# Local attention: the hi/lo split of the projection input moves to GpSimd with an eight-tile ring in `split`, and the V evacuation moves to VectorE

A Trainium2 kernel in raw Bass, reviewed for correctness before it was run.

## The reference

~~~python
import numpy as np
import jax
import jax.numpy as jnp
def _softmax(x, axis=-1):
    return jax.nn.softmax(x, axis=axis)
def _gelu(x):
    return jax.nn.gelu(x, approximate=True)
def _silu(x):
    return jax.nn.silu(x)
def _sigmoid(x):
    return jax.nn.sigmoid(x)
def _layernorm(x, axis=-1, eps=1e-05):
    m = jnp.mean(x, axis=axis, keepdims=True)
    v = jnp.var(x, axis=axis, keepdims=True)
    return (x - m) / jnp.sqrt(v + eps)
def _scatter_add(tgt, idx, src, axis=0):
    return tgt.at[idx].add(src)
def _segment_sum(src, seg, n):
    return jax.ops.segment_sum(src, seg, n)
kernel_name = 'mk_recurrent_d1_jaxref_r8_22ec8c'
def setup_inputs(seed: int=0):
    np.random.seed(seed)
    _w = jnp.asarray
    def _L0_attn_setup():
        import jax, jax.numpy as jnp
        import numpy as np
        N_HEADS = 16
        BLOCK_SIZE = 32
        def _rope(x):
            B, H, L, d = x.shape
            inv_freq = 1.0 / 10000.0 ** (jnp.arange(0, d, 2, dtype=jnp.float32) / d)
            t = jnp.arange(L, dtype=jnp.float32)[:, None] * inv_freq[None, :]
            cos, sin = (jnp.cos(t), jnp.sin(t))
            x1, x2 = (x[..., 0::2], x[..., 1::2])
            return jnp.concatenate([x1 * cos - x2 * sin, x2 * cos + x1 * sin], axis=-1)
        key = jax.random.key(seed)
        k1, k2, k3 = jax.random.split(key, 3)
        B, L, D = (2, 512, 128)
        x = jax.random.normal(k1, (B, L, D), dtype=jnp.float32)
        Wqkv = jax.random.normal(k2, (3 * D, D), dtype=jnp.float32) * 0.02
        Wout = jax.random.normal(k3, (D, D), dtype=jnp.float32) * 0.02
        return {'x': x, 'Wqkv': Wqkv, 'Wout': Wout}
    _L0_attn_in = _L0_attn_setup()
    def _L0_ffn_setup():
        import jax, jax.numpy as jnp
        import numpy as np
        DIM = 128
        DEPTH = 2
        HEADS = 8
        DIM_HEAD = 64
        WINDOW = 64
        INNER = HEADS * DIM_HEAD
        HID = int(DIM * 4 * 2 / 3)
        B, N = (2, 1024)
        QK_SCALE = 8.0
        def shift_token(t):
            t1, t2 = jnp.split(t, 2, axis=-1)
            t2 = jnp.pad(t2, ((0, 0), (1, 0), (0, 0)))[:, :-1]
            return jnp.concatenate([t1, t2], axis=-1)
        def l2norm(t):
            return t / jnp.clip(jnp.linalg.norm(t, axis=-1, keepdims=True), 1e-12)
        def rotate_half(x):
            x1, x2 = jnp.split(x, 2, axis=-1)
            return jnp.concatenate([-x2, x1], axis=-1)
        def rotary_xpos(q, k):
            n = q.shape[-2]
            half_idx = jnp.arange(0, DIM_HEAD, 2, dtype=jnp.float32)
            inv_freq = 1.0 / 10000.0 ** (half_idx / DIM_HEAD)
            t = jnp.arange(n, dtype=jnp.float32)
            freqs = t[:, None] * inv_freq[None, :]
            freqs = jnp.concatenate([freqs, freqs], axis=-1)
            base = (half_idx + 0.4 * DIM_HEAD) / (1.4 * DIM_HEAD)
            power = (t - n // 2) / float(WINDOW // 2)
            scale = base[None, :] ** power[:, None]
            scale = jnp.concatenate([scale, scale], axis=-1)
            cos, sin = (jnp.cos(freqs), jnp.sin(freqs))
            q = q * cos * scale + rotate_half(q) * sin * scale
            k = k * cos / scale + rotate_half(k) * sin / scale
            return (q, k)
        def local_attention(q, k, v):
            b, h, n, d = q.shape
            w = n // WINDOW
            bq = q.reshape(b, h, w, WINDOW, d) * QK_SCALE
            bk = k.reshape(b, h, w, WINDOW, d)
            bv = v.reshape(b, h, w, WINDOW, d)
            def look_around(t):
                p = jnp.pad(t, ((0, 0), (0, 0), (1, 0), (0, 0), (0, 0)))
                return jnp.concatenate([p[:, :, :w], p[:, :, 1:]], axis=3)
            bk, bv = (look_around(bk), look_around(bv))
            bt = jnp.arange(n).reshape(w, WINDOW)
            btp = jnp.pad(bt, ((1, 0), (0, 0)), constant_values=-1)
            btk = jnp.concatenate([btp[:w], btp[1:]], axis=1)
            sim = jnp.einsum('bhwid,bhwjd->bhwij', bq, bk)
            i = bt[:, :, None]
            j = btk[:, None, :]
            mask = (i < j) | (i > j + WINDOW) | (j == -1)
            sim = jnp.where(mask, -jnp.finfo(sim.dtype).max, sim)
            attn = jax.nn.softmax(sim, axis=-1)
            out = jnp.einsum('bhwij,bhwjd->bhwid', attn, bv)
            return out.reshape(b, h, n, d)
        def _layer(x, wqkv, qs, ksc, wo, lg, lb, w1, b1, w2, b2):
            b, n, _ = x.shape
            h = shift_token(x)
            qkv = h @ wqkv
            q, k, v = jnp.split(qkv, 3, axis=-1)
            to_heads = lambda t: t.reshape(b, n, HEADS, DIM_HEAD).transpose(0, 2, 1, 3)
            q, k, v = (to_heads(q), to_heads(k), to_heads(v))
            q = l2norm(q) * qs
            k = l2norm(k) * ksc
            q, k = rotary_xpos(q, k)
            o = local_attention(q, k, v)
            o = o.transpose(0, 2, 1, 3).reshape(b, n, INNER)
            x = x + o @ wo
            h = shift_token(x)
            mu = h.mean(-1, keepdims=True)
            var = h.var(-1, keepdims=True)
            h = (h - mu) / jnp.sqrt(var + 1e-05) * lg + lb
            h = h @ w1 + b1
            a, g = jnp.split(h, 2, axis=-1)
            h = a * jax.nn.gelu(g, approximate=False)
            x = x + h @ w2 + b2
            return x
        key = jax.random.key(seed)
        ks = jax.random.split(key, 6)
        return {'x': jax.random.normal(ks[0], (B, N, DIM), jnp.float32), 'wqkv': jax.random.normal(ks[1], (DEPTH, DIM, 3 * INNER), jnp.float32) * 0.02, 'q_scale': jnp.ones((DEPTH, DIM_HEAD), jnp.float32), 'k_scale': jnp.ones((DEPTH, DIM_HEAD), jnp.float32), 'wo': jax.random.normal(ks[2], (DEPTH, INNER, DIM), jnp.float32) * 0.02, 'ln_g': jnp.ones((DEPTH, DIM), jnp.float32), 'ln_b': jnp.zeros((DEPTH, DIM), jnp.float32), 'w1': jax.random.normal(ks[3], (DEPTH, DIM, 2 * HID), jnp.float32) * 0.02, 'b1': jnp.zeros((DEPTH, 2 * HID), jnp.float32), 'w2': jax.random.normal(ks[4], (DEPTH, HID, DIM), jnp.float32) * 0.02, 'b2': jnp.zeros((DEPTH, DIM), jnp.float32)}
    _L0_ffn_in = _L0_ffn_setup()
    _d = {'L0_attn_x': _L0_attn_in['x'], 'L0_attn_Wqkv': _L0_attn_in['Wqkv'], 'L0_attn_Wout': _L0_attn_in['Wout'], 'L0_ffn_wqkv': _L0_ffn_in['wqkv'], 'L0_ffn_q_scale': _L0_ffn_in['q_scale'], 'L0_ffn_k_scale': _L0_ffn_in['k_scale'], 'L0_ffn_wo': _L0_ffn_in['wo'], 'L0_ffn_ln_g': _L0_ffn_in['ln_g'], 'L0_ffn_ln_b': _L0_ffn_in['ln_b'], 'L0_ffn_w1': _L0_ffn_in['w1'], 'L0_ffn_b1': _L0_ffn_in['b1'], 'L0_ffn_w2': _L0_ffn_in['w2'], 'L0_ffn_b2': _L0_ffn_in['b2']}
    _x0 = _d['L0_attn_x']
    _d['L0_attn_x'] = jax.random.normal(jax.random.fold_in(jax.random.key(seed), 1), (4, 1024, 128), dtype=_x0.dtype)
    del _x0
    return _d
def reference(L0_attn_x, L0_attn_Wqkv, L0_attn_Wout, L0_ffn_wqkv, L0_ffn_q_scale, L0_ffn_k_scale, L0_ffn_wo, L0_ffn_ln_g, L0_ffn_ln_b, L0_ffn_w1, L0_ffn_b1, L0_ffn_w2, L0_ffn_b2):
    def _L0_attn_ref(x, Wqkv, Wout):
        import jax, jax.numpy as jnp
        import numpy as np
        N_HEADS = 16
        BLOCK_SIZE = 32
        def _rope(x):
            B, H, L, d = x.shape
            inv_freq = 1.0 / 10000.0 ** (jnp.arange(0, d, 2, dtype=jnp.float32) / d)
            t = jnp.arange(L, dtype=jnp.float32)[:, None] * inv_freq[None, :]
            cos, sin = (jnp.cos(t), jnp.sin(t))
            x1, x2 = (x[..., 0::2], x[..., 1::2])
            return jnp.concatenate([x1 * cos - x2 * sin, x2 * cos + x1 * sin], axis=-1)
        H, BS = (N_HEADS, BLOCK_SIZE)
        B, L, D = x.shape
        HD = D // H
        scale = HD ** (-0.5)
        nb = L // BS
        qkv = (x @ Wqkv.T).reshape(B, L, 3, H, HD).transpose(2, 0, 3, 1, 4)
        q, k, v = (qkv[0], qkv[1], qkv[2])
        q, k = (_rope(q), _rope(k))
        qb = q.reshape(B, H, nb, BS, HD)
        kb = k.reshape(B, H, nb, BS, HD)
        vb = v.reshape(B, H, nb, BS, HD)
        att = jnp.einsum('bhnqd,bhnkd->bhnqk', qb, kb) * scale
        causal = jnp.tril(jnp.ones((BS, BS), dtype=bool))
        att = jnp.where(causal, att, jnp.finfo(att.dtype).min)
        att = jax.nn.softmax(att, axis=-1)
        out = jnp.einsum('bhnqk,bhnkd->bhnqd', att, vb)
        out = out.reshape(B, H, L, HD).transpose(0, 2, 1, 3).reshape(B, L, D)
        return out @ Wout.T
    def _L0_ffn_ref(x, wqkv, q_scale, k_scale, wo, ln_g, ln_b, w1, b1, w2, b2):
        import jax, jax.numpy as jnp
        import numpy as np
        DIM = 128
        DEPTH = 2
        HEADS = 8
        DIM_HEAD = 64
        WINDOW = 64
        INNER = HEADS * DIM_HEAD
        HID = int(DIM * 4 * 2 / 3)
        B, N = (2, 1024)
        QK_SCALE = 8.0
        def shift_token(t):
            t1, t2 = jnp.split(t, 2, axis=-1)
            t2 = jnp.pad(t2, ((0, 0), (1, 0), (0, 0)))[:, :-1]
            return jnp.concatenate([t1, t2], axis=-1)
        def l2norm(t):
            return t / jnp.clip(jnp.linalg.norm(t, axis=-1, keepdims=True), 1e-12)
        def rotate_half(x):
            x1, x2 = jnp.split(x, 2, axis=-1)
            return jnp.concatenate([-x2, x1], axis=-1)
        def rotary_xpos(q, k):
            n = q.shape[-2]
            half_idx = jnp.arange(0, DIM_HEAD, 2, dtype=jnp.float32)
            inv_freq = 1.0 / 10000.0 ** (half_idx / DIM_HEAD)
            t = jnp.arange(n, dtype=jnp.float32)
            freqs = t[:, None] * inv_freq[None, :]
            freqs = jnp.concatenate([freqs, freqs], axis=-1)
            base = (half_idx + 0.4 * DIM_HEAD) / (1.4 * DIM_HEAD)
            power = (t - n // 2) / float(WINDOW // 2)
            scale = base[None, :] ** power[:, None]
            scale = jnp.concatenate([scale, scale], axis=-1)
            cos, sin = (jnp.cos(freqs), jnp.sin(freqs))
            q = q * cos * scale + rotate_half(q) * sin * scale
            k = k * cos / scale + rotate_half(k) * sin / scale
            return (q, k)
        def local_attention(q, k, v):
            b, h, n, d = q.shape
            w = n // WINDOW
            bq = q.reshape(b, h, w, WINDOW, d) * QK_SCALE
            bk = k.reshape(b, h, w, WINDOW, d)
            bv = v.reshape(b, h, w, WINDOW, d)
            def look_around(t):
                p = jnp.pad(t, ((0, 0), (0, 0), (1, 0), (0, 0), (0, 0)))
                return jnp.concatenate([p[:, :, :w], p[:, :, 1:]], axis=3)
            bk, bv = (look_around(bk), look_around(bv))
            bt = jnp.arange(n).reshape(w, WINDOW)
            btp = jnp.pad(bt, ((1, 0), (0, 0)), constant_values=-1)
            btk = jnp.concatenate([btp[:w], btp[1:]], axis=1)
            sim = jnp.einsum('bhwid,bhwjd->bhwij', bq, bk)
            i = bt[:, :, None]
            j = btk[:, None, :]
            mask = (i < j) | (i > j + WINDOW) | (j == -1)
            sim = jnp.where(mask, -jnp.finfo(sim.dtype).max, sim)
            attn = jax.nn.softmax(sim, axis=-1)
            out = jnp.einsum('bhwij,bhwjd->bhwid', attn, bv)
            return out.reshape(b, h, n, d)
        def _layer(x, wqkv, qs, ksc, wo, lg, lb, w1, b1, w2, b2):
            b, n, _ = x.shape
            h = shift_token(x)
            qkv = h @ wqkv
            q, k, v = jnp.split(qkv, 3, axis=-1)
            to_heads = lambda t: t.reshape(b, n, HEADS, DIM_HEAD).transpose(0, 2, 1, 3)
            q, k, v = (to_heads(q), to_heads(k), to_heads(v))
            q = l2norm(q) * qs
            k = l2norm(k) * ksc
            q, k = rotary_xpos(q, k)
            o = local_attention(q, k, v)
            o = o.transpose(0, 2, 1, 3).reshape(b, n, INNER)
            x = x + o @ wo
            h = shift_token(x)
            mu = h.mean(-1, keepdims=True)
            var = h.var(-1, keepdims=True)
            h = (h - mu) / jnp.sqrt(var + 1e-05) * lg + lb
            h = h @ w1 + b1
            a, g = jnp.split(h, 2, axis=-1)
            h = a * jax.nn.gelu(g, approximate=False)
            x = x + h @ w2 + b2
            return x
        for l in range(DEPTH):
            x = _layer(x, wqkv[l], q_scale[l], k_scale[l], wo[l], ln_g[l], ln_b[l], w1[l], b1[l], w2[l], b2[l])
        return x
    x = L0_attn_x
    xn = _layernorm(x, axis=-1)
    s = _L0_attn_ref(xn, L0_attn_Wqkv, L0_attn_Wout)
    g = _silu(_L0_ffn_ref(xn, L0_ffn_wqkv, L0_ffn_q_scale, L0_ffn_k_scale, L0_ffn_wo, L0_ffn_ln_g, L0_ffn_ln_b, L0_ffn_w1, L0_ffn_b1, L0_ffn_w2, L0_ffn_b2))
    x = x + s * g
    return x
_drawn_inputs = setup_inputs
def setup_inputs(seed=0):
    import zlib
    import numpy as np
    out = dict(_drawn_inputs(seed))
    spreads = {'L0_ffn_q_scale': (1.0, 0.6),
     'L0_ffn_k_scale': (1.0, 0.6),
     'L0_ffn_ln_g': (1.0, 0.6),
     'L0_ffn_ln_b': (0.0, 0.8),
     'L0_ffn_b1': (0.0, 0.8),
     'L0_ffn_b2': (0.0, 0.8)}
    factors = {'L0_attn_Wqkv': 5.064,
     'L0_attn_Wout': 5.05,
     'L0_ffn_wqkv': 8.0,
     'L0_ffn_wo': 8.0,
     'L0_ffn_w1': 8.0,
     'L0_ffn_w2': 8.0}
    for name, (base, spread) in spreads.items():
        noise = np.random.default_rng([zlib.crc32(name.encode()), seed]).standard_normal(out[name].shape)
        drawn = base * np.exp(spread * noise) if base else spread * noise
        out[name] = jnp.asarray(drawn.astype(out[name].dtype))
    for name, factor in factors.items():
        out[name] = (out[name] * factor).astype(out[name].dtype)
    return out
~~~

## The kernel before

This version passed the check below.

Parts that the change does not touch are left out, as marked.

~~~python
from contextlib import ExitStack
import numpy as np
import concourse.bass as bass
from concourse import mybir
from concourse.alu_op_type import AluOpType as ALU
ACT = mybir.ActivationFunctionType
AX_X = mybir.AxisListType.X
F32 = mybir.dt.float32
F32R = mybir.dt.float32r
BF16 = mybir.dt.bfloat16
I32 = mybir.dt.int32
P = 128
BATCH, SEQ, DIM = 4, 1024, 128
TOKENS = BATCH * SEQ
TILES = TOKENS // P
TPB = SEQ // P
CHUNK = 512
CHUNKS = TOKENS // CHUNK
CPB = SEQ // CHUNK
TPC = CHUNK // P
ROW = SEQ + 1
DEPTH = 2
HEADS, HD, WIN = 8, 64, 64
INNER = HEADS * HD
HID = int(DIM * 4 * 2 / 3)
PARTS = [(c, min(P, HID - c)) for c in range(0, HID, P)]
NPART = len(PARTS)
AH, AHD, ABLK = 16, 8, 32
GROUPS, INGRP = 4, 4
BLKS = P // ABLK
VW = AHD + 1
NEG = -1e30
EPS = 1e-5
EXP_AND_LN = 6
MAGIC = float(0x5F3759DF)
# ... lines 36 to 43 left out
def build(nc, a, out):
    with ExitStack() as ctx:
        def sb(name, shape, dt=F32):
            return ctx.enter_context(nc.sbuf_tensor(name, shape, dt))
        def sem(name):
            return ctx.enter_context(nc.semaphore(name))
        X = sb("X", [P, TOKENS])
        XS = [sb(f"XS{i}", [P, BATCH * ROW]) for i in range(2)]
        D = sb("D", [P, TOKENS])
        A_OUT = sb("A_OUT", [P, TOKENS])
# ... lines 54 to 91 left out
        V = sb("V", [P, 2, INNER])
        VB = sb("VB", [P, 2, INNER])
# ... lines 94 to 118 left out
        ps = ctx.enter_context(nc.psum_tensor("ps", [P, 8, CHUNK], F32))
# ... lines 120 to 205 left out
        l_oe = sem("l_oe")
        l_y = sem("l_y")
        gate_x = sem("gate_x")
        gate_silu = sem("gate_silu")
        gate_mul = sem("gate_mul")
        gate_out = sem("gate_out")
        stored = sem("stored")
        block = ctx.enter_context(nc.Block())
        def x_before_local(L):
            return CHUNKS + L * (TILES + CHUNKS)
        def x_before_ffn(L):
            return x_before_local(L) + TILES
        N_CONST = 8
        N_FFN = 3 + NPART
        NEWTON = 12
        def rstd_before(L, j):
            return NEWTON * (3 + L * (CHUNKS - 1) + (max(j - 1, 0) if isinstance(j, int) else j - 1))
        def xs_before_local(L):
            return 32 * (CHUNKS + L * (TILES + CHUNKS))
        def xs_before_ffn(L):
            return xs_before_local(L) + 32 * TILES
        SPLITS_BEFORE_L = [L * TILES for L in range(DEPTH)]
        def shifted(xs, j, width):
            per = SEQ // width
            return xs[:, bass.ds((j // per) * ROW + (j % per) * width, width)]
        def part(t, j, width):
            return t[:, bass.ds(j * width, width)]
        def hd(ap):
            return ap.rearrange("p (h d) -> p h d", h=HEADS)
        @block.sync
        def _(sp):
            for j in range(CHUNKS):
                sp.dma_start(part(D, j, CHUNK), part(a["xT"], j, CHUNK)).then_inc(lnx_in[j // 4], 16)
            loads = [(ident[:], a["ident"]), (raw[:, 0:4 * P], a["awt"][:, 0:4 * P]), (mask_in, a["masks"]),
                     (hmask[:], a["hmask"]), (pmask[:], a["pmask"]), (arot[:], a["arot"]),
                     (awv[:], a["awt"][:, 4 * P:5 * P]), (awo[:], a["awo"])]
            for dst, src in loads:
                sp.dma_start(dst, src).then_inc(const_in, 16)
            sp.dma_start(ltab[:], a["ltab"]).then_inc(ltab_in, 16)
            def load_attn(L):
                sp.dma_start(raw[:], a["wqkv"][L]).then_inc(attn_in, 16)
                sp.dma_start(scales[:], a["scales"][L]).then_inc(attn_in, 16)
            def load_wo(L):
                sp.dma_start(wo[:], a["wo"][L].rearrange("(c p) n -> p c n", p=P)).then_inc(wo_in, 16)
            def load_ffn(L):
# ... lines 251 to 254 left out
                sp.dma_start(b1[:], a["b1"][L]).then_inc(ffn_in, 16)
            def held(value):
                return value if isinstance(value, int) else sp.snap(value)
            def copy_shifted(xs, j, width, done, copied=None):
                per = SEQ // width
                col, src, done = held((j // per) * ROW + (j % per) * width), held(j * width), held(done)
                late = held(col + 1)
                if copied is not None:
                    copied = held(copied)
                    sp.wait_ge(xs_dma, copied)
                sp.wait_ge(x_new, done)
                sp.dma_start(xs[0:64, bass.ds(col, width)], X[0:64, bass.ds(src, width)]).then_inc(xs_dma, 16)
                sp.dma_start(xs[64:P, bass.ds(late, width)], X[64:P, bass.ds(src, width)]).then_inc(xs_dma, 16)
            load_wo(0)
            load_ffn(0)
# ... lines 270 to 273 left out
            for L in range(DEPTH):
# ... lines 275 to 277 left out
                def back(n, par):
# ... lines 279 to 283 left out
                    if live(n, -3, TILES):
                        sp.wait_ge(xs_dma, copied)
                    if live(n, 0, TILES):
                        sp.wait_ge(l_tre, turned)
                        wait(sp, l_score, scored)
                        sp.dma_start(kT[:, nxt, :, 0:WIN], kT[:, par, :, P:P + WIN]).then_inc(k_prev[nxt], 16)
                        sp.wait_ge(l_ve, done)
                        sp.dma_start(VB[64:P, par, :], V[0:64, par, :]).then_inc(v_prev[par], 16)
                        wait(sp, l_o, pv1)
                        sp.dma_start(VB[0:64, nxt, :], V[64:P, par, :]).then_inc(v_prev[nxt], 16)
                    if live(n, -2, TILES):
                        copy_shifted(XS[1], n - 2, P, x_before_local(L) + n - 1)
                if L == 0:
                    sp.wait_ge(zeros_made, 2)
                    sp.wait_ge(windows_zero, 1)
                    sp.dma_start(kT[:, 0, :, 0:WIN], kT[:, 1, :, P:P + WIN]).then_inc(k_prev[0], 16)
                    sp.dma_start(VB[0:64, 0, :], V[64:P, 1, :]).then_inc(v_prev[0], 16)
                steps(0, TILES + 1, back)
                sp.wait_ge(x_new, x_before_ffn(L))
                sp.wait_ge(xs_dma, xs_before_ffn(L))
                if L + 1 < DEPTH:
                    load_wo(L + 1)
# ... lines 306 to 311 left out
            for j in range(CHUNKS):
                col, made = held(j * CHUNK), held(j + 1)
                sp.wait_ge(gate_out, made)
                sp.dma_start(out[:, bass.ds(col, CHUNK)], x_in[:, bass.ds(col, CHUNK)]).then_inc(stored, 16)
            sp.wait_ge(k_prev[0], 16 * (TILES * DEPTH // 2 + 1))
            sp.wait_ge(v_prev[0], 32 * TILES * DEPTH // 2 + 16)
            sp.wait_ge(stored, 16 * CHUNKS)
        @block.tensor
        def _(pe):
# ... lines 321 to 346 left out
            def a_project(j, par):
# ... lines 348 to 351 left out
                if live(j, 0, CHUNKS):
                    pe.wait_ge(a_split, j + 1)
                    for c in range(4):
# ... lines 355 to 358 left out
                        mm3(ps[:, c, :], awt[:, 0, c * P:(c + 1) * P], awt[:, 1, c * P:(c + 1) * P],
                            split[:, par, 0, :], split[:, par, 1, :]).then_inc(a_qk_mm, 1)
                if norm:
                    variance(4 + 2 * j, 7)
# ... lines 363 to 406 left out
                    wait(pe, a_on, n)
                    ve = vexp[:, par, :].rearrange("p (b g c) -> p b g c", b=BLKS, g=GROUPS)
                    for g in range(GROUPS):
                        for b in range(BLKS):
                            last = mm(ps[32 * b:32 * b + 32, 6, g * 4 * VW:(g + 1) * 4 * VW],
                                      pT[:, par, g * P + 32 * b:g * P + 32 * b + 32], ve[:, b, g, :])
                    last.then_inc(a_o, 1)
            steps(-1, TILES - 2, a_tile)
            def layer(L, tail):
                pe.wait_ge(wqkv_made, 1 + L)
                base = L * TILES
                def project(c, hi, lo, made):
                    mm3(ps[:, c, :], hi, lo, wqkv[:, 0, c * INNER:(c + 1) * INNER],
                        wqkv[:, 1, c * INNER:(c + 1) * INNER]).then_inc(made, 1)
                def transposed(n, par, src, ready):
                    pe.wait_ge(ready, base + n + 1)
                    for c in range(4):
                        last = turn(ps[:, 3, c * P:(c + 1) * P], src[:, par, c * P:(c + 1) * P])
                    last.then_inc(l_tr, 1)
                def local(n, par):
                    nxt = 1 - par
                    now, ahead = [(split[:, i, 0, 0:P], split[:, i, 1, 0:P]) for i in (par, nxt)]
                    if live(n, 2, TILES):
                        pe.wait_ge(l_split, base + n + 3)
                        wait(pe, l_qm, base + n + 2)
                        project(0, *now, l_qk)
                    if live(n, 0, TILES):
                        wait(pe, x_new, (x_before_local(L) + n - 2) if not isinstance(n, int) or n > 2 else 0)
                        transposed(n, par, qr, l_qr)
                    def scores():
                        if live(n, 0, TILES):
                            pe.wait_ge(l_tre, 2 * (base + n + 1))
                            pe.wait_ge(k_prev[par], 16 * ((base + n) // 2 + 1))
                            wait(pe, l_exp, 8 * (base + n))
                            first = 1 if par else live_mask(n)
                            half = [slice(64 * i, 64 * i + 64) for i in range(2)]
                            for w, grp in ((0, 0), (1, 1), (1, 0), (0, 1)):
                                kind = 1 if w else first
                                mm(ps[half[w], 4 + grp, :], ident_bf[half[grp], half[grp]],
                                   lmask[half[grp], bass.ds(kind * CHUNK, CHUNK)], True, False)
                            for s in range(4):
                                for w, grp in ((0, 0), (1, 1), (1, 0), (0, 1)):
                                    last = mm(ps[half[w], 4 + grp, s * P:(s + 1) * P],
# ... lines 450 to 480 left out
                    if live(n, 1, TILES):
                        wait(pe, l_ve, base + n + 1)
                        project(2, *ahead, l_v)
                    turned_probs(1)
# ... lines 485 to 487 left out
                    if live(n, -1, TILES):
                        wait(pe, l_oe, base + n - 1)
                        m = base + n - 1
                        pe.wait_ge(l_pTe, 2 * m + 2)
                        pe.wait_ge(l_ve, m + 1)
                        pe.wait_ge(v_prev[nxt], 32 * (m // 2 + 1))
                        for s in range(4):
                            for w in range(2):
                                for grp in range(2):
                                    h = 2 * s + grp
                                    vv = (V if w else VB)[:, nxt, h * HD:(h + 1) * HD]
                                    last = mm(ps[64 * grp:64 * grp + 64, 7, s * P + 64 * w:s * P + 64 * w + 64],
                                              vv, pT[:, grp, s * P + 64 * w:s * P + 64 * w + 64])
                        last.then_inc(l_o, 1)
                def bias_products():
                    pe.wait_ge(l_exp, 8 * (base + TILES))
# ... lines 504 to 556 left out
                def ffn(j, par):
                    def up(c):
                        if live(j, 0, CHUNKS):
                            u, n = PARTS[c]
                            for side, off in ((0, HID), (1, 0)):
# ... lines 562 to 566 left out
                                mm3(ps[0:n, 1 + 2 * c + side, :], w1[:, 0, w], w1[:, 1, w], split[:, par, 0, :],
                                    split[:, par, 1, :]).then_inc(ffn_a if side else ffn_g, 1)
                    if live(j, 3, CHUNKS):
                        wait(pe, ln_scaled, fb + j + 2)
# ... lines 571 to 583 left out
                    if live(j, -1, CHUNKS):
                        wait(pe, x_new, (x_before_ffn(L) + j - 1) if not isinstance(j, int) or j > 1 else 0)
                        for c, (u, n) in enumerate(PARTS):
                            pe.wait_ge(ffn_hid, NPART * (fb + j - 1) + c + 1)
# ... lines 588 to 599 left out
        def _(act):
# ... lines 601 to 608 left out
            def a_project(j, par):
                act.wait_ge(x_new, j + 1)
                wait(act, a_qk_mm, 4 * (j - 1))
                nc.scalar.activation(split[:, par, 0, :], part(X, j, CHUNK), ACT.Copy).then_inc(a_hi, 1)
            load_exp_and_ln()
            for j in range(4):
# ... lines 615 to 621 left out
            def a_tile(n, par):
                nxt = 1 - par
                if live(n, 2, TILES):
# ... lines 625 to 627 left out
                    nc.scalar.activation(xst[:, par].rearrange("p b (r t) -> p b r t", r=INGRP),
                                         part(X, n + 2, P).rearrange("p (b t) -> p b t", b=BLKS).unsqueeze(2)
                                         .broadcast_to([P, BLKS, INGRP, ABLK]), ACT.Copy).then_inc(a_stat, 1)
                if live(n, -1, TILES):
                    act.wait_ge(a_oT, n)
                    nc.scalar.activation(oAT[:, nxt, :], ps[:, 7, 0:P], ACT.Copy).then_inc(a_oTe, 1)
                if live(n, 0, TILES):
                    act.wait_ge(a_pT, n + 1)
                    wait(act, a_o, n - 1)
                    nc.scalar.activation(pT[:, par, :], ps[:, 5, :], ACT.Copy).then_inc(a_pTe, 1)
                if live(n, 1, TILES):
                    act.wait_ge(a_sub, n + 2)
                    nc.scalar.activation(pA[:, nxt, :], pA[:, nxt, :], ACT.Exp,
                                         scale=float(AHD) ** -0.5).then_inc(a_exp, 1)
                if live(n, -1, TILES):
                    act.wait_ge(a_s, n)
                    nc.scalar.activation(part(A_OUT, n - 1, P), ps[:, 7, 0:P], ACT.Copy).then_inc(a_done, 1)
            act.wait_ge(a_rot, 2 * CHUNKS)
            steps(-2, TILES - 1, a_tile)
            for L in range(DEPTH):
                base = L * TILES
                def local(n, par):
                    nxt = 1 - par
                    def square(c):
                        act.wait_ge(l_qk, 2 * (base + n + 2) + c + 1)
                        wait(act, l_norm, base + n + 2)
                        nc.scalar.activation(sq[:, c, :], ps[:, c, :], ACT.Square).then_inc(l_sq, 1)
                    def turned_probs(grp):
                        act.wait_ge(l_pT, 2 * (base + n - 1) + grp + 1)
                        nc.scalar.activation(pT[:, grp, :], ps[:, 6, :], ACT.Copy).then_inc(l_pTe, 1)
                    def output():
                        act.wait_ge(l_o, base + n - 1)
                        wait(act, l_y, base + n - 3)
                        nc.scalar.activation(oT[:, par, :], ps[:, 7, :], ACT.Copy).then_inc(l_oe, 1)
                    scores_done = isinstance(n, int) and n == TILES
                    if scores_done:
                        output()
                    if live(n, 2, TILES):
                        square(0)
                    if live(n, 0, TILES):
                        act.wait_ge(l_tr, 2 * (base + n) + 1)
                        nc.scalar.activation(qT[:, par, :, :], ps[:, 3, :].rearrange("p (c t) -> p c t", c=4),
                                             ACT.Copy).then_inc(l_tre, 1)
                    if live(n, 0, TILES):
                        act.wait_ge(l_v, base + n + 1)
                        wait(act, l_o, base + n - 1)
                        if live(n, -1, TILES):
                            act.wait_ge(v_prev[nxt], 32 * ((base + n - 1) // 2 + 1))
                        nc.scalar.activation(V[:, par, :], ps[:, 2, :], ACT.Copy).then_inc(l_ve, 1)
                    if live(n, -1, TILES):
                        wait(act, l_o, base + n - 1)
                        turned_probs(0)
                    if live(n, 0, TILES):
                        act.wait_ge(l_tr, 2 * (base + n) + 2)
                        nc.scalar.activation(kT[:, par, :, WIN:WIN + P], ps[:, 3, :].rearrange("p (c t) -> p c t", c=4),
                                             ACT.Copy).then_inc(l_tre, 1)
                    if live(n, 2, TILES):
                        square(1)
                    if live(n, -1, TILES):
                        turned_probs(1)
                    if live(n, 2, TILES):
                        act.wait_ge(l_norm, base + n + 3)
                        nc.scalar.activation(lognt[:, 0, :], nt[:], ACT.Relu, bias=floor[:, 0:1]).then_inc(l_floor, 1)
                    if live(n, -2, TILES) and not scores_done:
                        output()
                    if live(n, 2, TILES):
                        act.wait_ge(l_floor, base + n + 3)
                        nc.scalar.activation(lognt[:, 1, :], lognt[:, 0, :], ACT.Ln,
                                             bias=floor[:, 1:2]).then_inc(l_log, 1)
                    for grp in range(2):
# ... lines 698 to 717 left out
                fb, nb = L * CHUNKS, (1 + L) * CHUNKS
                def squares(j, slot):
                    act.wait_ge(ln_centred, nb + j + 1)
                    act.wait_ge(ln_var, nb + j - 1)
                    nc.scalar.activation(sq[:, slot, :], part(D, j, CHUNK), ACT.Square).then_inc(ln_squared, 1)
                def ffn(j, par):
                    if live(j, 3, CHUNKS):
# ... lines 725 to 731 left out
                    if live(j, 2, CHUNKS):
                        act.wait_ge(ln_scaled, fb + j + 3)
                        wait(act, ffn_a, NPART * (fb + j + 1))
                        nc.scalar.activation(split[:, par, 0, :], tA[:], ACT.Copy).then_inc(ffn_hi, 1)
                    if L + 1 == DEPTH and live(j, -3, CHUNKS):
                        act.wait_ge(x_new, x_before_ffn(L) + j - 2)
# ... lines 738 to 745 left out
                for j, t in enumerate((tA, tB)):
                    act.wait_ge(ln_scaled, fb + j + 1)
                    nc.scalar.activation(split[:, j, 0, :], t[:], ACT.Copy).then_inc(ffn_hi, 1)
                act.wait_ge(bias_made, 1 + L)
                if L + 1 < DEPTH:
# ... lines 751 to 754 left out
        def _(dve):
            v = nc.vector
            def rstd_links(variances, j, w, before, first, last):
                y, s, u = newt[:, 0, 0:w], newt[:, 0, 16:16 + w], newt[:, 1, 0:w]
                for k in range(first, last + 1):
                    if not isinstance(before, int) or before + k > 1:
                        dve.wait_ge(ln_rstd, before + k - 1)
                    if k == 1:
                        to = s if len(variances.shape) == 2 else s.rearrange("p (c k) -> p c k", k=4)
                        ins = v.tensor_scalar(to, variances, EPS, None, ALU.add)
                    elif k == 2:
                        ins = v.tensor_scalar(y.bitcast(I32), s.bitcast(I32), 1, None, ALU.logical_shift_right)
                    elif k == 3:
                        ins = v.tensor_scalar(y.bitcast(I32), y.bitcast(I32), -1.0, MAGIC, ALU.mult, ALU.add)
                    elif k % 3 == 1:
                        ins = v.tensor_tensor(u, s, y, ALU.mult)
                    elif k % 3 == 2:
                        ins = v.scalar_tensor_tensor(u, u, -0.5, y, ALU.mult, ALU.mult)
                    else:
                        to = rstd[:, bass.ds(j * 4, w)] if k == NEWTON else y
                        ins = v.scalar_tensor_tensor(to, u, 1.5, y, ALU.add, ALU.mult)
                    ins.then_inc(ln_rstd, 1)
            def split_into(slot, src, width, made, value):
                hi, lo = split[:, slot, 0, 0:width], split[:, slot, 1, 0:width]
                v.tensor_copy(hi, src).then_inc(split_hi, 1)
                dve.wait_ge(split_hi, value + 1)
                v.tensor_tensor(lo, src, hi.bitcast(F32), ALU.subtract).then_inc(made, 1)
            def centre(base, j, src, bank):
                dve.wait_ge(ln_mean, base + j + 1)
                v.tensor_tensor(part(D, j, CHUNK), src, ps[:, bank, :], ALU.subtract).then_inc(ln_centred, 1)
            dve.wait_ge(ones_made, 1)
            v.memset(floor[:, 0:1], -1e-24)
            v.memset(floor[:, 1:2], 1e-24)
            v.tensor_scalar(mean_c[:], ones[:, 0:1], 1.0 / DIM, None, ALU.mult)
            v.tensor_scalar(mean_w[:], ones[:], 1.0 / DIM, None, ALU.mult).then_inc(const_made, 1)
            def clear_first(xs):
                for b in range(BATCH):
                    last = v.memset(xs[64:P, b * ROW:b * ROW + 1], 0.0)
                last.then_inc(zeros_made, 1)
            clear_first(XS[0])
            dve.wait_ge(lnx_in[0], 64)
            for j in range(4):
                centre(0, j, part(D, j, CHUNK), j)
            dve.wait_ge(ln_var, 2)
            rstd_links(ps[:, 7, 0:8], 0, 8, 0, 1, NEWTON)
            dve.wait_ge(const_in, 16 * N_CONST)
            v.tensor_copy(awt[:, 0, :], raw[:, 0:4 * P]).then_inc(awt_hi, 1)
            v.tensor_copy(ident_bf[:], ident[:])
            v.tensor_copy(lmask[:], mask_in[:, 0:2 * CHUNK])
            v.tensor_copy(amask[:], mask_in[:, 2 * CHUNK:2 * CHUNK + P])
            dve.wait_ge(awt_hi, 1)
            v.tensor_tensor(awt[:, 1, :], raw[:, 0:4 * P], awt[:, 0, :].bitcast(F32), ALU.subtract).then_inc(awt_made, 1)
            dve.wait_ge(ln_var, 4)
            rstd_links(ps[:, 5, 8:16], 2, 8, NEWTON, 1, NEWTON)
            dve.wait_ge(lnx_in[1], 64)
            def a_project(j, par):
# ... lines 811 to 826 left out
                if live(j, 1, CHUNKS):
                    dve.wait_ge(a_hi, j + 2)
                    dve.wait_ge(x_new, j + 2)
                    v.tensor_tensor(split[:, nxt, 1, :], part(X, j + 1, CHUNK), split[:, nxt, 0, :].bitcast(F32),
                                    ALU.subtract).then_inc(a_split, 1)
                if norm:
                    centre(0, 5 + 2 * j, part(D, 5 + 2 * j, CHUNK), 6)
# ... lines 834 to 840 left out
            def a_tile(n, par):
                nxt = 1 - par
                if live(n, 1, TILES):
# ... lines 844 to 848 left out
                    v.tensor_tensor(pA[:, nxt, :].rearrange("p (g h k) -> p g h k", g=GROUPS, h=INGRP), sc,
                                    amax[:, nxt, :].rearrange("p (g h) -> p g h", g=GROUPS).unsqueeze(3)
                                    .broadcast_to([P, GROUPS, INGRP, ABLK]), ALU.subtract).then_inc(a_sub, 1)
                    dve.wait_ge(a_v, n + 2)
                    wait(dve, a_o, n)
# ... lines 854 to 876 left out
            def attn_lo(L):
                dve.wait_ge(wqkv_hi, 1 + L)
                v.tensor_tensor(wqkv[:, 1, :], raw[:], wqkv[:, 0, :].bitcast(F32), ALU.subtract).then_inc(wqkv_made, 1)
            steps(-1, 6, a_tile)
            attn_tables(0, 0)
# ... lines 882 to 888 left out
            def ffn_weights(L):
# ... lines 890 to 892 left out
                v.scalar_tensor_tensor(w1[:, 1, :], raw1[:], vecs[:, 0:1], w1[:, 0, :].bitcast(F32), ALU.mult,
                                       ALU.subtract).then_inc(w1_made, 1)
            def ffn_bias(L):
                dve.wait_ge(bias_mm, 1 + L)
# ... lines 897 to 901 left out
            def layer(L, tail):
                dve.wait_ge(wqkv_made, 1 + L)
                base = L * TILES
                def inverse_sums(n, slot):
                    dve.wait_ge(l_exp, 8 * (base + n + 1))
                    v.reciprocal(rinv[:, slot, 4:8], rsum[:, slot, 4:8]).then_inc(l_rinv, 1)
                def add_to_x(n):
                    dve.wait_ge(l_y, base + n + 1)
                    x = part(X, n, P)
                    v.tensor_tensor(x, x, ps[:, 3, 0:P], ALU.add).then_inc(x_new, 1)
                def local(n, par):
# ... lines 913 to 926 left out
                        dve.wait_ge(l_rnorm, base + n + 2)
                        v.tensor_tensor(hd(kn[:]), hd(ps[:, 1, :]),
                                        ss[:, (n + 1) % 3, 8:16].unsqueeze(2).broadcast_to([P, HEADS, HD]),
                                        ALU.mult).then_inc(l_kn, 1)
                        wait(dve, l_tr, 2 * (base + n) - 1)
                        dve.wait_ge(l_qm, base + n + 2)
                        v.tensor_tensor(qr[:, nxt, :], tA[:], tB[:], ALU.add).then_inc(l_qr, 1)
                    if live(n, -1, TILES):
                        inverse_sums(n - 1, nxt)
                    if live(n, 2, TILES):
                        pos = ((n + 2) % TPB) * HD
                        dve.wait_ge(l_sq, 2 * (base + n + 2) + 1)
                        wait(dve, l_qr, base + n + 2)
                        v.tensor_tensor(hd(tA[:]), hd(ps[:, 0, :]), row8(0, pos, 0, HD), ALU.mult)
                        v.tensor_tensor(hd(tB[:])[:, :, 0:32], hd(ps[:, 0, :])[:, :, 32:64], row8(1, pos, 0, 32), ALU.mult)
                        v.tensor_tensor(hd(tB[:])[:, :, 32:64], hd(ps[:, 0, :])[:, :, 0:32], row8(1, pos, 32, 32),
                                        ALU.mult).then_inc(l_qm, 1)
                        wait(dve, l_floor, base + n + 2)
                        v.tensor_reduce(nt[:, 0:8], hd(sq[:, 0, :]), AX_X, ALU.add)
                        dve.wait_ge(l_sq, 2 * (base + n + 2) + 2)
                        v.tensor_reduce(nt[:, 8:16], hd(sq[:, 1, :]), AX_X, ALU.add).then_inc(l_norm, 1)
                    maxima(0)
                    scaled_maxima(0)
                    if live(n, 3, TILES):
                        wait(dve, l_v, base + n + 2)
                        split_into(nxt, shifted(XS[0], n + 3, P), P, l_split, SPLITS_BEFORE_L[L] + n + 3)
                    maxima(1)
                    scaled_maxima(1)
                    if live(n, -2, TILES):
                        add_to_x(n - 2)
                    if live(n, 0, TILES):
                        dve.wait_ge(l_exp, 8 * (base + n) + 4)
                        v.reciprocal(rinv[:, par, 0:4], rsum[:, par, 0:4]).then_inc(l_rinv, 1)
                def row8(tab, pos, off, width):
                    return lrot[:, tab, bass.ds(pos + off, width)].unsqueeze(1).broadcast_to([P, HEADS, width])
                if L == 0:
                    dve.wait_ge(xs_dma, xs_before_local(0))
                    local(-3, 1)
                    a_tile(TILES - 1, 1)
                    local(-2, 0)
                    local(-1, 1)
                    dve.wait_ge(a_done, TILES)
                    clear_first(XS[1])
                else:
                    dve.wait_ge(xs_dma, xs_before_ffn(L - 1) + 32)
                    local(-3, 1)
                    tail(CHUNKS, 0)
                    local(-2, 0)
                    tail(CHUNKS + 1, 1)
                    local(-1, 1)
                    dve.wait_ge(xs_dma, xs_before_local(L))
                steps(0, TILES - 2, local)
                fb, nb = L * CHUNKS, (1 + L) * CHUNKS
                gate = L + 1 == DEPTH
                def links(j, first, last, bank, chunks=1):
# ... lines 982 to 984 left out
                    rstd_links(variances, j, 4 * chunks, rstd_before(L, j), first, last)
                def lows(j, slot, t):
                    dve.wait_ge(ln_scaled, fb + j + 1)
                    dve.wait_ge(ffn_hi, fb + j + 1)
                    v.tensor_tensor(split[:, slot, 1, :], t[:], split[:, slot, 0, :].bitcast(F32),
                                    ALU.subtract).then_inc(ffn_lo, 1)
                def ffn(j, par):
                    def hidden(c):
                        if live(j, -1, CHUNKS):
# ... lines 994 to 996 left out
                            v.scalar_tensor_tensor(hid[0:n, c, :], ps[0:n, 2 + 2 * c, :], bias1[0:n, c:c + 1],
                                                   gel[c][0:n, :], ALU.add, ALU.mult).then_inc(ffn_hid, 1)
                    wait(dve, ffn_y, (fb + j - 1) if live(j, -1, CHUNKS) else 0)
                    hidden(0)
                    if live(j, 3, CHUNKS):
# ... lines 1002 to 1065 left out
        def _(pool):
# ... lines 1067 to 1069 left out
            g.memset(kT[:, 1, :, P:P + WIN], 0.0).then_inc(windows_zero, 1)
            pool.wait_ge(const_in, 16 * N_CONST)
            for s in range(2):
                last = g.tensor_copy(vexp[:, s, :].rearrange("p (b h c) -> p b h c", h=INGRP, c=VW)[:, :, :, AHD],
                                     pmask[:].unsqueeze(1).broadcast_to([P, BLKS * GROUPS, INGRP]))
            last.then_inc(vones_made, 1)
            def norm_diag(j, slot, used):
                wait(pool, ln_bcast, used)
                g.tensor_tensor(diag[:, slot, :].rearrange("p (k t) -> p k t", k=4),
                                ident[:].unsqueeze(1).broadcast_to([P, 4, P]),
                                rstd[:, bass.ds(j * 4, 4)].unsqueeze(2).broadcast_to([P, 4, P]),
                                ALU.mult).then_inc(ln_diag, 1)
            def a_project(j, par):
                if live(j, 2, CHUNKS):
                    norm_diag(j + 2, par, j + 1)
                if live(j, 0, CHUNKS):
                    for i, (dst, s, t) in enumerate(((qA, tA, tB), (kR, kA, kB))):
                        pool.wait_ge(a_tab, 4 * j + 2 * i + 2)
                        g.tensor_tensor(part(dst, j, CHUNK), s[:], t[:], ALU.add).then_inc(a_rot, 1)
            for half in range(3):
                pool.wait_ge(ln_rstd, NEWTON * (half + 1))
                if half < 2:
                    a_project(2 * half - 2, 0)
                    a_project(2 * half - 1, 1)
            steps(2, CHUNKS - 1, a_project)
            pool.wait_ge(a_rot, 2 * CHUNKS)
            def a_tile(n, par):
                if live(n, 0, TILES):
                    wait(pool, a_score, n - 1)
                    g.tensor_tensor(kexp[:, par, :].rearrange("p (b h k) -> p b h k", b=BLKS, h=INGRP),
                                    part(kR, n, P).rearrange("p (b k) -> p b k", b=BLKS).unsqueeze(2)
# ... lines 1101 to 1104 left out
            for L in range(DEPTH):
                base = L * TILES
                def row8(tab, pos, off, width):
                    return lrot[:, tab, bass.ds(pos + off, width)].unsqueeze(1).broadcast_to([P, HEADS, width])
                def normalise(m, slot, grp):
                    pool.wait_ge(l_rinv, 2 * (base + m) + grp + 1)
                    p4 = prob[:, slot, grp, :].rearrange("p (s k) -> p s k", s=4)
                    g.tensor_tensor(p4, p4, rinv[:, slot, 4 * grp:4 * grp + 4].unsqueeze(2).broadcast_to([P, 4, P]),
                                    ALU.mult).then_inc(l_prob, 1)
                def local(n, par):
                    nxt = 1 - par
                    if live(n, -1, TILES):
                        normalise(n - 1, nxt, 1)
                    if live(n, 1, TILES):
                        pos = ((n + 1) % TPB) * HD
                        pool.wait_ge(l_kn, base + n + 2)
                        wait(pool, l_kr, base + n + 1)
                        g.tensor_tensor(hd(kA[:]), hd(kn[:]), row8(2, pos, 0, HD), ALU.mult)
                        g.tensor_tensor(hd(kB[:])[:, :, 0:32], hd(kn[:])[:, :, 32:64], row8(3, pos, 0, 32), ALU.mult)
                        g.tensor_tensor(hd(kB[:])[:, :, 32:64], hd(kn[:])[:, :, 0:32], row8(3, pos, 32, 32),
                                        ALU.mult).then_inc(l_km, 1)
                        pool.wait_ge(l_km, base + n + 2)
                        wait(pool, l_tr, 2 * (base + n))
                        g.tensor_tensor(kr[:, nxt, :], kA[:], kB[:], ALU.add).then_inc(l_kr, 1)
                    if live(n, 0, TILES):
                        normalise(n, par, 0)
                steps(-1, TILES - 2, local)
                local(TILES - 1, 1)
                local(TILES, 0)
                pool.wait_ge(l_tr, 2 * (base + TILES))
                nb = (1 + L) * CHUNKS
                pool.wait_ge(ln_rstd, rstd_before(L, 2))
                norm_diag(0, 0, nb - 1)
                norm_diag(1, 1, nb)
                def ffn_norm(j, par):
                    pool.wait_ge(ln_rstd, rstd_before(L, j + 1))
                    norm_diag(j, par, nb + j - 1)
                steps(2, CHUNKS - 1, ffn_norm)
def shape_constants():
    f = np.float32
    c = {}
    c["ident"] = np.eye(P, dtype=f)
    i = np.arange(P) % WIN
    k = np.arange(2 * WIN)
    ok = np.where(k[None] < WIN, k[None] >= i[:, None], k[None] - WIN <= i[:, None])
    first = ok & (k[None] >= WIN)
    local = [np.tile(np.where(m, 0, NEG), (1, 4)) for m in (first, ok)]
    i, k = np.arange(P) % ABLK, np.arange(ABLK)
    c["masks"] = np.concatenate(local + [np.tile(np.where(k[None] <= i[:, None], 0, NEG), (1, INGRP))], 1).astype(f)
# ... lines 1154 to 1172 left out
def kernel(L0_attn_x, L0_attn_Wqkv, L0_attn_Wout, L0_ffn_wqkv, L0_ffn_q_scale, L0_ffn_k_scale, L0_ffn_wo,
# ... lines 1174 to 1196 left out
    ins = {n: nc.dram_tensor(f"in_{n}", x.shape, mybir.dt.from_np(x.dtype), kind="ExternalInput").ap()
           for n, x in arrays.items()}
    out = nc.dram_tensor("out_T", (DIM, TOKENS), F32, kind="ExternalOutput").ap()
# ... lines 1200 to 1203 left out
~~~

## The change

The change rebalances the engines in the local-attention layers. GpSimd now splits each shifted tile of `XS[0]` into its float32r high part and its remainder. All of `split` (two slots of four 128-column tiles) serves as a ring guarded by `l_v`. VectorE, relieved of the split, takes over from ScalarE the copy of the V projection out of PSUM bank 2.

~~~diff
--- before.py
+++ after.py
@@ -223,9 +223,8 @@
         def xs_before_local(L):
             return 32 * (CHUNKS + L * (TILES + CHUNKS))
         def xs_before_ffn(L):
             return xs_before_local(L) + 32 * TILES
-        SPLITS_BEFORE_L = [L * TILES for L in range(DEPTH)]
         def shifted(xs, j, width):
             per = SEQ // width
             return xs[:, bass.ds((j // per) * ROW + (j % per) * width, width)]
         def part(t, j, width):
@@ -424,9 +423,10 @@
                         last = turn(ps[:, 3, c * P:(c + 1) * P], src[:, par, c * P:(c + 1) * P])
                     last.then_inc(l_tr, 1)
                 def local(n, par):
                     nxt = 1 - par
-                    now, ahead = [(split[:, i, 0, 0:P], split[:, i, 1, 0:P]) for i in (par, nxt)]
+                    now, ahead = [[split[:, (m // TPC) % 2, i, (m % TPC) * P:(m % TPC + 1) * P] for i in range(2)]
+                                  for m in (n + 2, n + 1)]
                     if live(n, 2, TILES):
                         pe.wait_ge(l_split, base + n + 3)
                         wait(pe, l_qm, base + n + 2)
                         project(0, *now, l_qk)
@@ -667,14 +667,8 @@
                     if live(n, 0, TILES):
                         act.wait_ge(l_tr, 2 * (base + n) + 1)
                         nc.scalar.activation(qT[:, par, :, :], ps[:, 3, :].rearrange("p (c t) -> p c t", c=4),
                                              ACT.Copy).then_inc(l_tre, 1)
-                    if live(n, 0, TILES):
-                        act.wait_ge(l_v, base + n + 1)
-                        wait(act, l_o, base + n - 1)
-                        if live(n, -1, TILES):
-                            act.wait_ge(v_prev[nxt], 32 * ((base + n - 1) // 2 + 1))
-                        nc.scalar.activation(V[:, par, :], ps[:, 2, :], ACT.Copy).then_inc(l_ve, 1)
                     if live(n, -1, TILES):
                         wait(act, l_o, base + n - 1)
                         turned_probs(0)
                     if live(n, 0, TILES):
@@ -773,13 +767,8 @@
                     else:
                         to = rstd[:, bass.ds(j * 4, w)] if k == NEWTON else y
                         ins = v.scalar_tensor_tensor(to, u, 1.5, y, ALU.add, ALU.mult)
                     ins.then_inc(ln_rstd, 1)
-            def split_into(slot, src, width, made, value):
-                hi, lo = split[:, slot, 0, 0:width], split[:, slot, 1, 0:width]
-                v.tensor_copy(hi, src).then_inc(split_hi, 1)
-                dve.wait_ge(split_hi, value + 1)
-                v.tensor_tensor(lo, src, hi.bitcast(F32), ALU.subtract).then_inc(made, 1)
             def centre(base, j, src, bank):
                 dve.wait_ge(ln_mean, base + j + 1)
                 v.tensor_tensor(part(D, j, CHUNK), src, ps[:, bank, :], ALU.subtract).then_inc(ln_centred, 1)
             dve.wait_ge(ones_made, 1)
@@ -944,13 +933,16 @@
                         wait(dve, l_floor, base + n + 2)
                         v.tensor_reduce(nt[:, 0:8], hd(sq[:, 0, :]), AX_X, ALU.add)
                         dve.wait_ge(l_sq, 2 * (base + n + 2) + 2)
                         v.tensor_reduce(nt[:, 8:16], hd(sq[:, 1, :]), AX_X, ALU.add).then_inc(l_norm, 1)
+                    if live(n, 0, TILES):
+                        dve.wait_ge(l_v, base + n + 1)
+                        wait(dve, l_o, base + n - 1)
+                        if live(n, -1, TILES):
+                            dve.wait_ge(v_prev[nxt], 32 * ((base + n - 1) // 2 + 1))
+                        v.tensor_copy(V[:, par, :], ps[:, 2, :]).then_inc(l_ve, 1)
                     maxima(0)
                     scaled_maxima(0)
-                    if live(n, 3, TILES):
-                        wait(dve, l_v, base + n + 2)
-                        split_into(nxt, shifted(XS[0], n + 3, P), P, l_split, SPLITS_BEFORE_L[L] + n + 3)
                     maxima(1)
                     scaled_maxima(1)
                     if live(n, -2, TILES):
                         add_to_x(n - 2)
@@ -1125,11 +1117,23 @@
                                         ALU.mult).then_inc(l_km, 1)
                         pool.wait_ge(l_km, base + n + 2)
                         wait(pool, l_tr, 2 * (base + n))
                         g.tensor_tensor(kr[:, nxt, :], kA[:], kB[:], ALU.add).then_inc(l_kr, 1)
+                    if live(n, 3, TILES):
+                        m = n + 3
+                        wait(pool, l_v, base + m - 2 * TPC + 1)
+                        if m == 0:
+                            pool.wait_ge(xs_dma, xs_before_local(0) if L == 0 else xs_before_ffn(L - 1) + 32)
+                        elif m == TPC:
+                            pool.wait_ge(xs_dma, xs_before_local(L))
+                        x_m, slot, cols = shifted(XS[0], m, P), (m // TPC) % 2, bass.ds((m % TPC) * P, P)
+                        g.tensor_copy(split[:, slot, 0, cols], x_m).then_inc(split_hi, 1)
+                        pool.wait_ge(split_hi, base + m + 1)
+                        g.tensor_tensor(split[:, slot, 1, cols], x_m, split[:, slot, 0, cols].bitcast(F32),
+                                        ALU.subtract).then_inc(l_split, 1)
                     if live(n, 0, TILES):
                         normalise(n, par, 0)
-                steps(-1, TILES - 2, local)
+                steps(-3, TILES - 2, local)
                 local(TILES - 1, 1)
                 local(TILES, 0)
                 pool.wait_ge(l_tr, 2 * (base + TILES))
                 nb = (1 + L) * CHUNKS
~~~

## The check

The check is the build for the chip, then a run in the instruction-level simulator with its race detector on. The run must end, and the outputs must be finite and agree with the reference within bounds. The ways it can end:

A. it passes
B. a data race: two accesses to the same memory (SBUF, PSUM or DRAM) that nothing orders, a PSUM bank conflict among them
C. a semaphore race: a wait that different increments can meet, or an increment or clear that is not ordered with a wait and can change what the wait sees
D. deadlock or hang: instructions wait on each other for ever, whether the build finds the cycle, the simulator stops, or the run times out
E. NaN or inf turns up in an output or on the way
F. wrong values: finite, but they differ from the reference by more than the check allows
G. a read of memory that was never written or still holds another tile's data, or an access out of bounds
H. the build refuses the kernel: no space, an operand or instruction that the hardware rules do not allow, or a check of the builder such as low-precision accumulation
I. the chip stops the program with an error

## The review, before the run

`steps` and `live` are not shown. The new `m == 0` and the plain slice bounds on the PE side only make sense if `n` is a Python int, so the loops are taken as unrolled.

**V copy on VectorE.** `l_ve` still gets one increment per tile, now from DVE alone. The three waits moved with the copy: `l_v >= base+n+1`, `l_o >= base+n-1` and `v_prev[nxt]`. PE still holds bank 2 with `wait(pe, l_ve, base + n + 1)`. V appears to be fp32 and a PSUM source is legal on DVE.

One ordering cannot be closed from the text. The copy now sits behind `dve.wait_ge(l_sq, 2 * (base + n + 2) + 2)`, which needs the k projection of tile n+2. PE must issue that projection before `project(2, *ahead, l_v)`, or the two wait on each other. The ScalarE order (`square(1)` before `turned_probs(1)`) suggests that it does.

**Counts.** `split_hi` and `l_split` are incremented only by Pool, once per tile. The wait `split_hi >= base+m+1` equals the old `SPLITS_BEFORE_L[L]+n+3+1`. PE waits `l_split >= base+n+3` for tile n+2, and `ahead` is tile n+1, already covered. Pool starts at n=-3, so m covers 0..31.

**Ring inside one layer.** Tile m shares its place with tile m-8, whose last read is its V projection, `l_v` = base+m-7. That is exactly `base + m - 2 * TPC + 1`. Safe.

**Layer 0 entry.** Pool has waited `a_tab` up to 32, which follows the last `a_qk_mm`. The attention reads of `split` are therefore over. `xs_dma >= 256` covers all of `XS[0]`. Safe.

**Layer 1 entry deserves the least trust.** `split` is also the FFN's operand buffer. ACT writes `split[:, par, 0, :]`, DVE `lows` writes the remainder, and PE `up(c)` reads `split[:, par, ...]`. Even chunks use slot 0 and odd chunks slot 1.

Tiles 0..3 of layer 1 go into slot 0, so they must follow PE's `up` for chunk 6 of layer 0. The waits that Pool executes at m=0 are:
- `l_v >= 32+0-7 = 25`, long satisfied by layer 0;
- `xs_dma >= xs_before_ffn(0) + 32 = 1312`, which is the copy of FFN chunk 0 only.

Before that, Pool's last work is `ffn_norm(7)`. It waits for the rstd of chunk 7 (`ln_rstd >= 120`) and `ln_bcast >= 14`, the broadcast of chunk 5. The rstd of chunk 7 must exist by the end of FFN step 4, because the rstd links run three chunks ahead (`live(j, 3, CHUNKS)`). ACT writes the high part of chunk 6 in step 4 (`live(j, 2, CHUNKS)`), and PE reads it in step 6. Nothing Pool has waited for is later than that read.

Pool can therefore write `split[:, 0, 0, 0:128]` and its remainder while chunk 6 is still being read there. Tile 1 adds no gate against the FFN either.

In the old code the same `xs_dma` wait sufficed because DVE issued the split. Its program order put `local(-3)` after `hidden` of chunk 6, and `local(-2)` after `tail(CHUNKS, 0)`, which did chunk 7. Pool has no such history. At m=4 the wait for 1536 means every FFN output is copied, so slot 1 is safe; only slot 0 is exposed.

**Other points.** Tiles 0..3 of `XS[0]` lie within the copied chunk 0, including the shifted half. Pool reads only SBUF and waits on its own `split_hi` between the two instructions. Reuse of `XS[0]` by the FFN copies follows `l_split` through PE and `x_new`. The float32r rounding now happens in a Pool copy, a small numeric risk.

If the race were not reported, FFN chunk 6 would get mixed data and the values would be wrong.

Chances: A 7%, B 81%, C 1%, D 5%, E 1%, F 3%, G 0.5%, H 1%, I 0.5%.

Forecast: B

## The result

The version failed with a data race.

~~~text
RaceCondition: Single-core race (core 0)
READ(split) without proper synchronization with prior op WRITE(split) which is Pool instruction #331, but this READ is only synchronized with Pool instructions through #330.
Prior Instruction I-16334 :  PL TensorCopy wait:S[xs_dma]>=1312 out=[dt.float32r@split_set:[[2048, 128], [1, 128]]] in=[dt.float32@XS0_set:[[4100, 128], [1, 128]]]  update:S[split_hi]++1
Current Instruction I-5972 :  PE Matmult wait:S[ffn_gelu]>=16 out=[dt.float32@ps_set+512:[[4096, 128], [1, 512]]] in=[dt.float32r@split_set:[[2048, 128], [1, 512]], dt.float32r@w1_set+341:[[1364, 128], [1, 128]]] start_tensor_calc=True stop_tensor_calc=False tile_size=(128, 128) tile_position=(0, 0) 
~~~

## The repair

A later version passed the same check. Against the failing version:

~~~diff
--- before.py
+++ after.py
@@ -1117,20 +1117,22 @@
                                         ALU.mult).then_inc(l_km, 1)
                         pool.wait_ge(l_km, base + n + 2)
                         wait(pool, l_tr, 2 * (base + n))
                         g.tensor_tensor(kr[:, nxt, :], kA[:], kB[:], ALU.add).then_inc(l_kr, 1)
                     if live(n, 3, TILES):
                         m = n + 3
                         wait(pool, l_v, base + m - 2 * TPC + 1)
                         if m == 0:
                             pool.wait_ge(xs_dma, xs_before_local(0) if L == 0 else xs_before_ffn(L - 1) + 32)
+                            wait(pool, ffn_a, NPART * (L * CHUNKS - 1))
                         elif m == TPC:
                             pool.wait_ge(xs_dma, xs_before_local(L))
+                            wait(pool, ffn_a, NPART * L * CHUNKS)
                         x_m, slot, cols = shifted(XS[0], m, P), (m // TPC) % 2, bass.ds((m % TPC) * P, P)
                         g.tensor_copy(split[:, slot, 0, cols], x_m).then_inc(split_hi, 1)
                         pool.wait_ge(split_hi, base + m + 1)
                         g.tensor_tensor(split[:, slot, 1, cols], x_m, split[:, slot, 0, cols].bitcast(F32),
                                         ALU.subtract).then_inc(l_split, 1)
                     if live(n, 0, TILES):
                         normalise(n, par, 0)
                 steps(-3, TILES - 2, local)
                 local(TILES - 1, 1)
~~~

## Why

**The two accesses.** `split` has 2 slots × 2 parts × 512 columns, which is the 2048-element row in the message. The Pool instruction writes from offset 0 over 128 columns: slot 0, high part, first tile.

It waits for `S[xs_dma]>=1312`. That is `xs_before_ffn(0) + 32` = 32·8 + 32·32 + 32, so it is the `m == 0` copy of layer 1, on the trip `n = -3`.

The matmul reads 512 columns from the same offset. Its other operand starts at 341 = `HID` in `w1`, and its output is bank 1 (`ps_set+512`). That fits `up(0)`, side 0, on an even chunk.

`ffn_gelu>=16` fits layer 0's chunk 6. With one increment per part, part 0 of chunk 5 makes 3·5 + 1 = 16. The lines that set this wait are left out, so the chunk number is an inference.

**The cause.** `split` is also the operand buffer of the FFN. ACT writes `split[:, par, 0, :]`, DVE's `lows` writes the remainder, and PE's `up` reads both.

The moved code has two gates at layer 1, `m == 0`:

- `wait(pool, l_v, base + m - 2 * TPC + 1)` asks for 25, which local attention of layer 0 reached before its FFN.
- `xs_before_ffn(L - 1) + 32` says that one FFN output chunk has been copied into `XS[0]`. It protects the source, not the destination.

Pool's preceding work in program order is `ffn_norm`, which runs ahead of `up`. So nothing orders the copy after PE's reads of chunk 6. In the run the copy came first, and PE was ordered only after Pool's #330.

**Why the earlier version was safe.** DVE did the split. Its `local(-3, 1)` followed FFN trip 7 (the loop itself is left out above), whose `hidden` consumes the side-1 products of chunk 6. `tail(CHUNKS, 0)` did the same for chunk 7 before slot 1 was filled. The `xs_dma` wait was carried to Pool; this program order could not be.

**The repair.** The line that removes the fault is `wait(pool, ffn_a, NPART * (L * CHUNKS - 1))`. For L = 1 it waits for 21.

`up` increments `ffn_a` once per part, with the side-1 product, which is that part's last read of `split`. So 21 means that chunks 0 to 6 have been read in full. The ACT and DVE writes those matmuls consumed come earlier still. Tiles 1 to 3 follow on Pool in program order. This is a cure: it supplies the missing order on the last readers of slot 0.

The second line, `wait(pool, ffn_a, NPART * L * CHUNKS)`, waits for 24 before slot 1 is filled. By the counts it looks redundant. `xs_before_local(1)` = 1536 already needs all eight FFN outputs copied, and chunk 7's output depends on its `up` products. A repair without this line was not run.

In layer 0 the two values are -3 and 0. They demand nothing, provided the `wait` helper, left out above, skips them.

The V copy on VectorE, the eight-tile ring and PE's new slices are unchanged in the passing version.

**Not settled.** The checker stopped at one pair. Whether it would also have reported the remainder write, tiles 1 to 3 or a clash with ACT's or DVE's write is not shown. Nor is how far the outputs would have been off.

## On a chip

Yes. The Trainium skill's "Trainium Architecture — The Big Picture" says that engines run independent streams ordered only by semaphores and that unsynchronised access to the same memory is a real hazard. If Pool ran ahead as it did here, PE could multiply layer-1 data in place of FFN data and give wrong values with no error; the harm on a chip was not run and depends on timing.

## The review in hindsight

The forecast was right. The deciding step was to note that "`split` is also the FFN's operand buffer" and then to list the waits that Pool passes shortly before the `m == 0` copy, with numbers, among them 25 on `l_v`, 1312 on `xs_dma`, 120 on `ln_rstd`. None of them follows PE's last read of slot 0. The message shows exactly that write, with the 1312 wait, against a read of slot 0 by `up`.

The review also explained why the same `xs_dma` wait had sufficed on DVE: "Pool has no such history." It limited the exposure to slot 0, which agrees with the repair's second wait being redundant by count.

It named chunk 6; the `ffn_gelu>=16` in the message points to chunk 6 too. Its doubt about a cycle through the V copy on VectorE was not borne out, since the passing version keeps that copy and its waits.

## What to carry to other kernels

When work moves to another engine, list what the old engine's program order guaranteed as well as the waits beside the moved lines, because only the waits move with the text. For every buffer the moved code writes, find its last reader in the previous phase and a semaphore that this reader raises, then compare the awaited value with that count. A wait that shows the source is ready need not show that the destination is free. A ring's guard at distance one lap counts users inside the ring; it need not cover another phase that borrows the same buffer.
